# A change to a kernel

A Trainium2 kernel in raw Bass. Each change is traced through the code before it is run; then its result is given, and at the end why.

## The inputs

From the reference program:

~~~python
kernel_name = 'mk_early_fusion_d2_tok_img256_r4_02622d'
~~~

The reference program's inputs, by name, type and shape:

~~~text
x: float32 [8, 3, 64, 64]
txt: float32 [8, 77, 64]
L0_tok_ln1_g: float32 [192]
L0_tok_ln1_b: float32 [192]
L0_tok_W1: float32 [192, 64]
L0_tok_b1: float32 [64]
L0_tok_ln2_g: float32 [64]
L0_tok_ln2_b: float32 [64]
L0_tok_Wp1: float32 [64, 64]
L0_tok_bp1: float32 [64]
L0_tok_lnp_g: float32 [64]
L0_tok_lnp_b: float32 [64]
L0_tok_Wp2: float32 [64, 64]
L0_tok_bp2: float32 [64]
L0_attn_ln_g: float32 [64]
L0_attn_ln_b: float32 [64]
L0_attn_w_qkv: float32 [64, 768]
L0_attn_w_out: float32 [256, 64]
L0_attn_b_out: float32 [64]
L0_attn_res_kernel: float32 [8, 1, 33, 1]
L0_ffn_Wr: float32 [64, 8]
L0_ffn_br: float32 [8]
L0_ffn_ln_g: float32 [8, 64]
L0_ffn_ln_b: float32 [8, 64]
L0_ffn_W1: float32 [8, 64, 256]
L0_ffn_b1: float32 [8, 256]
L0_ffn_W2: float32 [8, 256, 64]
L0_ffn_b2: float32 [8, 64]
L1_attn_e: float32 [4, 512, 64]
L1_attn_p: float32 [512, 64]
L1_attn_ln_scale: float32 [64]
L1_attn_W_q: float32 [8, 64, 64]
L1_attn_W_k: float32 [8, 64, 64]
L1_attn_W_v: float32 [8, 64, 64]
L1_attn_W_o: float32 [64, 512]
L1_attn_gamma: float32 [1, 8, 1, 1]
L1_ffn_sW1: float32 [64, 64]
L1_ffn_sb1: float32 [64]
L1_ffn_sW2: float32 [64, 128]
L1_ffn_sb2: float32 [128]
L1_ffn_sW3: float32 [128, 64]
L1_ffn_sb3: float32 [64]
L1_ffn_eW1: float32 [4, 64, 128]
L1_ffn_eb1: float32 [4, 128]
L1_ffn_eW2: float32 [4, 128, 64]
L1_ffn_eb2: float32 [4, 64]
L1_ffn_eW3: float32 [4, 64, 64]
L1_ffn_eb3: float32 [4, 64]
L1_ffn_gW: float32 [64, 4]
L1_ffn_gb: float32 [4]
~~~

## The kernel

This version passes the check below. Parts that the changes do not touch are left out, as marked.

~~~python
from contextlib import ExitStack
import numpy as np
import concourse.bass as bass
from concourse import mybir
F32 = mybir.dt.float32
F32R = mybir.dt.float32r
ALU = mybir.AluOpType
ACT = mybir.ActivationFunctionType
AX = mybir.AxisListType
B = 8
D = 64
NI = 64
NX = 77
# ... lines 14 to 16 left out
PAD = -N % LM
GRP = (N + PAD) // LM
ZL = PAD // GRP
NL = LM - ZL + 1
U = NI + NX + 1
UT = U // 2
KP = 96
UL = U + KP
H = 8
DH = 32
SC = DH ** -0.5
# ... lines 28 to 40 left out
ROOT = float(np.sqrt(ZL))
C_ID, C_CEN, C_AVG, C_AVP, C_D, C_NS, C_IOTA, C_EPS, C_EPS2, C_DV, C_KW, C_II, C_SEL = (
    0, 128, 192, 320, 448, 539, 571, 579, 580, 581, 582, 584, 648)
C_W = 648 + E0 // 2 * 128
def shape_constants():
# ... lines 46 to 51 left out
    c[:NL, C_D:C_D + NL] = 1.0
    c[0, C_D:C_D + NL] = ROOT
# ... lines 54 to 58 left out
    c[:, C_DV] = 1.0
    c[0, C_DV] = ROOT
# ... lines 61 to 63 left out
    c[D:, C_II:C_II + D] = np.eye(D)
    for e in range(E0):
        for row in (e, 32 + e):
            c[row, C_SEL + e * D:C_SEL + (e + 1) * D] = 1.0
    return c
V_B1, V_G2, V_B2, V_BP1, V_GP, V_BP, V_BP2, V_GA, V_BA, V_BO, V_LS, V_SB1 = range(12)
V_FG, V_FB = 12, 20
V_W = 28
W_P1, W_P2, W_QKV, W_R, W_G, W_S1, W_S2, W_E1, W_Q, W_K, W_VT, W_OT, W_F1 = (
    0, 64, 128, 896, 904, 908, 972, 1100, 1612, 2124, 2636, 3148, 3660)
W_W = 3660 + E0 * EH
M_Q, M_VT, M_OT, M_F1 = W_Q - W_E1, W_VT - W_E1, W_OT - W_E1, W_F1 - W_E1
Y_S1, Y_S2, Y_E1, Y_Q, Y_K, Y_F1, Y_VO = 0, 64, 192, 704, 1216, 1728, 1728 + E0 * EH
Y_W = Y_VO + H * D
# ... lines 78 to 84 stand in the diff
         "f_hx", "f_res"]
LOOP3 = ["m_h", "m_g", "m_w", "m_wb", "m_y", "m_yw", "m_s"]
LOOP4 = ["d_x", "d_norm", "d_q2", "d_q", "d_k", "d_qa", "d_ka", "d_sq", "d_v", "d_vm", "d_s", "d_cl", "d_e", "d_pv", "d_half", "d_res"]
LOOP5 = ["g_l1", "g_s1", "g_h1", "g_l2", "g_s2", "g_h2", "g_gate", "g_gb", "g_l3", "g_yg", "g_ga", "g_hf", "g_fin", "g_os", "g_put"]
def program(nc, xpatch, txt, w1, ln1, vec, mat, wide, const, out):
    with ExitStack() as ctx:
        def sb(name, shape, dt=F32):
            return ctx.enter_context(nc.sbuf_tensor(name, shape, dt))
        sems = {}
        def sem(name):
            if name not in sems:
                sems[name] = nc.alloc_semaphore(name=name)
            return sems[name]
        def phase_over():
# ... lines 99 to 101 left out
        PS = ctx.enter_context(nc.psum_tensor("PS", [128, 8, 512], F32))
        CO = sb("CO", [128, C_W])
# ... lines 104 to 110 left out
        ident = CO[:, C_ID:C_ID + 128]
        NG = sb("NG", [128, H + 2])
        FB1 = sb("FB1", [128, 2 * E0])
        WU = sb("WU", [1, 1])
        WH = sb("WH", [128, Y_W], F32R)
        WL = sb("WL", [128, Y_W], F32R)
        SEL = sb("SEL", [128, E0 // 2 * 128], F32R)
        RC = sb("RC", [NL, 1])
        RCK = sb("RCK", [NL, 1])
        HT = sb("HT", [KP, B, NP])
        first = ExitStack()
        def fs(name, shape, dt=F32):
            return first.enter_context(nc.sbuf_tensor(name, shape, dt))
        TAP = fs("TAP", [128, HALO + 1, D])
        HU = fs("HU", [KP, B, U])
        XL = fs("XL", [D, B, U])
        HX = fs("HX", [D, B, U])
# ... lines 128 to 134 stand in the diff
        def at(i, n, k):
            return i * n + (k + 1)
        def started(eng, names):
            for name in names:
                eng.sem_inc(sem(name), 1)
        def nxt(i, o, n, k):
            return i * n + (o * n + k + 1)
        FREE = {"d_cl": 4, "d_e": 3, "d_pv": 3, "d_res": 1}
        def atb(name, i, o, n, k):
            return i * (2 * n) + (o * n + k + 1 + FREE.get(name, 0))
        def batches(eng, body):
            with eng.Fori(0, B // 2 - 1) as i:
                body(i, 0, True)
# ... lines 148 to 150 left out
        def warm(function):
            nc.scalar.activation(WU[:, :], CO[0:1, 0:1], function)
        def need(eng, *waits):
            for name, value in waits:
                eng.wait_ge(sem(name), value)
            eng.wait_ge(s_load, 16)
# ... lines 157 to 160 left out
        def ln_pe(pe, tag, src, ready, chunks, width, norms=1):
# ... lines 162 to 164 left out
            for c in range(chunks):
                o = c % 2 * D
                last = nc.tensor.matmul(PS[o:o + D, c // 2, 0:width], CO[0:KP, C_CEN:C_CEN + D], src(c),
# ... lines 168 to 170 left out
            for p in range(pairs):
                pe.wait_ge(sem(tag + "_squared"), p + 1)
                for g, first in enumerate(firsts):
                    k = 2 * (p * G + g)
                    last = nc.tensor.matmul(PS[0:size, 4, k:k + 2], LSQ[:, p, first:first + size],
                                            CO[:, C_AVG:C_AVG + 2 * D:D], start=True, stop=True)
            last.then_inc(sem(tag + "_var"), 1)
            for n in range(norms):
                for p in range(pairs):
# ... lines 180 to 182 left out
                    for g, first in enumerate(firsts):
                        k = 2 * (p * G + g)
                        last = nc.tensor.matmul(
                            PS[:, 4 + p, first:first + size],
                            LSW[0:size, n, k:k + 2, :].rearrange("p a d -> p (a d)"),
                            ident[0:size, 0:size], start=True, stop=True)
                    last.then_inc(sem(tag + "_spread"), 1)
        def ln_act(act, tag, chunks, width, twice):
# ... lines 191 to 197 left out
            for n, t in enumerate(twice):
                nc.scalar.activation(LST[0:size, n, 0:K], PS[0:size, 4, 0:K],
                                     ACT.Sqrt, scale=1.0 + EPS if t else 1.0,
                                     bias=col(CO, C_EPS2 if t else C_EPS, size)).then_inc(sem(tag + "_rooted"), 1)
            act.wait_ge(sem(tag + "_inv"), 1)
            for n in range(len(twice)):
                for p in range(chunks // 2):
                    k = slice(2 * p * len(firsts), 2 * (p + 1) * len(firsts))
                    m = 2 * len(firsts)
                    nc.scalar.copy(LSW[0:size, n, k, :], LST[0:size, n, k].unsqueeze(2).broadcast_to([size, m, D])
                                   ).then_inc(sem(tag + "_widened"), 1)
        def ln_dve(dve, tag, chunks, width, outs):
# ... lines 210 to 216 left out
            nc.vector.reciprocal(roots, roots).then_inc(sem(tag + "_inv"), 1)
            for n, dst in enumerate(outs):
                for p in range(pairs):
# ... lines 220 to 222 left out
                    for o in range(2):
                        half = slice(o * D, (o + 1) * D)
                        nc.vector.tensor_tensor(dst(2 * p + o), LCE[half, p, 0:width], PS[half, 4 + p, 0:width],
                                                ALU.mult).then_inc(sem(tag + "_done"), 1)
        def short_ln_pe(pe, tag, src, ready, chunks, width):
            pe.wait_ge(*ready)
            for c in range(chunks):
                o = c % 2 * D
                last = nc.tensor.matmul(PS[o:o + D, c // 2, 0:width], CO[0:KP, C_CEN:C_CEN + D], src(c),
# ... lines 232 to 234 left out
            for p in range(chunks // 2):
                pe.wait_ge(sem(tag + "_squared"), p + 1)
                nc.tensor.matmul(PS[:, 4 + p, 0:width], CO[:, C_AVG:C_AVG + 128], LSQ[:, p, 0:width],
                                 start=True, stop=True).then_inc(sem(tag + "_var"), 1)
        def short_ln_act(act, tag, chunks, width, twice):
# ... lines 240 to 243 left out
            for p in range(chunks // 2):
                act.wait_ge(sem(tag + "_var"), p + 1)
                for n, t in enumerate(twice):
                    nc.scalar.activation(LST[:, p, n, 0:width], PS[:, 4 + p, 0:width],
                                         ACT.Sqrt, scale=1.0 + EPS if t else 1.0,
                                         bias=col(CO, C_EPS2 if t else C_EPS)).then_inc(sem(tag + "_rooted"), 1)
        def short_ln_dve(dve, tag, chunks, width, outs):
            k = len(outs)
            for n, dst in enumerate(outs):
                for p in range(chunks // 2):
                    dve.wait_ge(sem(tag + "_rooted"), p * k + n + 1)
                    nc.vector.reciprocal(LST[:, p, n, 0:width],
                                         LST[:, p, n, 0:width]).then_inc(sem(tag + "_inv"), 1)
                    dve.wait_ge(sem(tag + "_inv"), n * (chunks // 2) + p + 1)
                    for o in range(2):
                        half = slice(o * D, (o + 1) * D)
                        nc.vector.tensor_tensor(dst(2 * p + o), PS[half, p, 0:width], LST[half, p, n, 0:width],
                                                ALU.mult).then_inc(sem(tag + "_done"), 1)
        S = ExitStack()
# ... lines 263 to 285 left out
        with nc.Block() as block:
            @block.sync
            def _(sp):
                sp.dma_start(XA0[:, :], xpatch[0:128, :]).then_inc(sem("patches"), 16)
                sp.dma_start(XA1[:, :], xpatch[128:PF, :]).then_inc(sem("patches"), 16)
                sp.dma_start(CO[:, 0:C_SEL], const[:, 0:C_SEL]).then_inc(sem("patches"), 16)
                sp.dma_start(G1A[:, :], ln1[0:128, :]).then_inc(s_load, 16)
                sp.dma_start(G1B[:, :], ln1[128:PF, :]).then_inc(s_load, 16)
                sp.dma_start(W1A[:, :], w1[0:128, :]).then_inc(s_load, 16)
                sp.dma_start(W1B[:, :], w1[128:PF, :]).then_inc(s_load, 16)
                sp.dma_start(VE[:, :], vec).then_inc(s_load, 16)
                sp.dma_start(CO[:, C_SEL:C_W], const[:, C_SEL:C_W]).then_inc(s_load, 16)
                sp.dma_start(HU[0:D, :, NI:NI + NX], txt.rearrange("f (b n) -> f b n", b=B)).then_inc(s_load, 16)
                sp.wait_ge(sem("seq_built"), 2)
                flat = XC[:, :, :].rearrange("p b w -> p (b w)")
                sp.dma_start(flat[D:128, 0:B * CW - 1], flat[0:D, 1:B * CW]).then_inc(sem("seq_shift"), 16)
                sp.wait_ge(sem("seq_shift"), 16)
            @block.scalar
            def _(act):
# ... lines 305 to 312 left out
                nc.scalar.activation(XS[:, :], PS[:, 1, :], ACT.Sqrt, bias=col(CO, C_EPS)).then_inc(sem("p_std"), 1)
# ... lines 314 to 329 left out
                nc.scalar.mul(XAP[0:D, :, U + 1:U + NL], XAP[0:D, :, U + 1:U + NL], 1.0 / GRP).then_inc(sem("pooled"), 1)
            @block.gpsimd
            def _(pool):
                for k, pad in enumerate((TK[D:KP, :], HU[D:KP, :, :], HU[0:D, :, U - 1:U], XC[:, :, :],
# ... lines 334 to 336 left out
                    nc.gpsimd.memset(pad, 0.0).then_inc(sem("zeroed"), 1)
                    pool.wait_ge(sem("zeroed"), k + 1)
                pool.wait_ge(sem("wides"), 16)
                for t in range(2):
                    wo = WI[:, X_WO + t * D:X_WO + (t + 1) * D].unsqueeze(1).broadcast_to([128, TAPS, D])
                    kd = WI[:, X_KD + t * TAPS:X_KD + (t + 1) * TAPS].unsqueeze(2).broadcast_to([128, TAPS, D])
                    nc.gpsimd.tensor_tensor(WOK[:, t, 0:TAPS * D].rearrange("p (k o) -> p k o", o=D),
                                            wo, kd, ALU.mult).then_inc(sem("wok"), 1)
# ... lines 345 to 348 left out
                for o in range(0, 2 * E0, 4):
                    nc.gpsimd.tensor_tensor(MF[:, o * 128:(o + 4) * 128].rearrange("p (e n) -> p e n", e=2),
                                            MB[:, M_F1 + o * 128:M_F1 + (o + 4) * 128].rearrange("p (e n) -> p e n", e=2), VE[:, V_FG + o // 2:V_FG + o // 2 + 2].unsqueeze(2)
                                            .broadcast_to([128, 2, EH]), ALU.mult)
                nc.gpsimd.tensor_scalar(MB[:, M_Q:M_Q + 2 * H * D], MB[:, M_Q:M_Q + 2 * H * D],
                                        VE[:, V_LS:V_LS + 1], None, ALU.mult).then_inc(sem("wqk"), 1)
                for k, (y, w, n) in enumerate(((Y_S1, MA[:, W_S1:W_E1], Y_E1), (Y_E1, MB[:, 0:Y_F1 - Y_E1], Y_F1 - Y_E1),
# ... lines 356 to 367 left out
            def _(pe):
                pe.wait_ge(sem("patches"), 48)
                avp = CO[:, C_AVP:C_AVP + 128]
# ... lines 371 to 387 left out
                short_ln_pe(pe, "a", lambda c: HU[:, 2 * c:2 * c + 2, :].rearrange("p b n -> p (b n)"), (sem("stream"), 1), 4, 2 * U)
# ... lines 389 to 410 left out
            def _(dve):
# ... lines 412 to 416 left out
                v.reciprocal(XQ0[:, :], XS[:, :]).then_inc(sem("p_rstd"), 1)
                dve.wait_ge(sem("p_rstd"), 1)
                v.tensor_tensor(XA0[:, :], XC0[:, :], XQ0[:, :], ALU.mult).then_inc(sem("p_norm"), 1)
                v.tensor_tensor(XA1[:, :], XC1[:, :], XQ0[0:D, :], ALU.mult).then_inc(sem("p_norm"), 1)
                dve.wait_ge(sem("p_norm"), 2)
                dve.wait_ge(s_load, 16 * 7)
                v.tensor_scalar(XC0[:, :], XA0[:, :], G1A[:, 0:1], G1A[:, 1:2], ALU.mult, ALU.add).then_inc(sem("p_aff"), 1)
                v.tensor_scalar(XC1[:, :], XA1[:, :], G1B[:, 0:1], G1B[:, 1:2], ALU.mult, ALU.add).then_inc(sem("p_aff"), 1)
# ... lines 425 to 428 left out
                v.tensor_scalar(TN[:, :], TN[:, :], VE[0:D, V_G2:V_G2 + 1], VE[0:D, V_B2:V_B2 + 1], ALU.mult, ALU.add
# ... lines 430 to 434 left out
                v.tensor_scalar(XA1[:, :], TN[:, :], VE[0:D, V_GP:V_GP + 1], VE[0:D, V_BP:V_BP + 1], ALU.mult, ALU.add
# ... lines 436 to 441 left out
                short_ln_dve(dve, "a", 4, 2 * U, [lambda c: flat(XL, c), lambda c: flat(HX, c)])
                dve.wait_ge(sem("a_done"), 8)
                v.tensor_scalar(XAP[0:D, :, 0:U - 1], HX[:, :, 0:U - 1], VE[0:D, V_GA:V_GA + 1], VE[0:D, V_BA:V_BA + 1],
                                ALU.mult, ALU.add).then_inc(sem("a_in"), 1)
                dve.wait_ge(sem("a_in"), 1)
                dve.wait_ge(sem("zeroed"), FILL_XC)
                v.tensor_copy(XC[0:D, :, HALO:HALO + COPIES * NI].rearrange("p b (r n) -> p b r n", r=COPIES),
                              XAP[0:D, :, 0:NI].unsqueeze(2).broadcast_to([D, B, COPIES, NI])).then_inc(sem("seq_built"), 1)
                v.tensor_copy(XC[0:D, :, HALO + COPIES * NI:HALO + N], XAP[0:D, :, NI:NI + NX]).then_inc(sem("seq_built"), 1)
                dve.wait_ge(sem("seq_built"), 2)
                first = GRP - PAD % GRP
                v.tensor_reduce(XAP[0:D, :, U + 1:U + 2], XC[0:D, :, HALO:HALO + first], AX.X, ALU.add
                                ).then_inc(sem("pool_raw"), 1)
                v.tensor_reduce(XAP[0:D, :, U + 2:U + NL],
                                XC[0:D, :, HALO + first:HALO + N].rearrange("p b (j t) -> p b j t", t=GRP),
                                AX.X, ALU.add).then_inc(sem("pool_raw"), 1)
# ... lines 458 to 461 left out
                v.tensor_scalar(NG[:, :], WI[:, X_GAM:X_GAM + H + 2], -1.0, None, ALU.mult)
# ... lines 463 to 465 left out
        S = ExitStack()
        XS = ts("XS_", [KP, UL])
        XW = ts("XW", [128, CW])
        QM = ts("QM", [128, 2, UL])
        KM = ts("KM", [128, 2, 4, UL])
        VU = ts("VU", [KP, 2, H * DH])
        AS = ts("AS", [KP, 2, H, SW])
        M3 = ts("M3", [NL, H])
        E3 = ts("E3", [KP, H, U])
# ... lines 475 to 478 left out
        P1 = ts("P1", [KP, 2 * H, NL])
        Z1 = ts("Z1", [UT, 3, 2 * H])
        PT = ts("PT", [KP, 2, H, U])
        ST = ts("ST", [KP, H, SW])
        TA = ts("TA", [KP, H, SW])
        TX = ts("TX", [KP, H, SW])
        TD = ts("TD", [NL, H, SW])
        UU = ts("UU", [KP, H, DH])
        OO = ts("OO", [128, 2, U])
        pads = [AS[D:KP, :, :, :]] + [x[D:KP, :, :] for x in (E3, P1, ST, TA, TX, UU)] + [
            P3[D:KP, :, :, :], VU[D:KP, :, :], PT[D:KP, :, :, :], KM[:, :, :, :]]
        short = ExitStack()
        def ss(name, shape):
# ... lines 492 to 601 stand in the diff
        short.close()
        HALVES = 2 * ITERS
        TAPS_AT = (0, 3, 2, 2, 1, 1, 1, 1, 0, 4, 0, 2)
        assert sum(TAPS_AT) == HALO + 1
        heads4 = lambda x: x.rearrange("p (g n) -> p g n", g=4)
        SMALL = slice(NL, SW)
        with nc.Block() as block:
            @block.sync
            def _(sp):
                started(sp, LOOP2)
                sp.sem_inc(sem("f_started"), 1)
            @block.tensor
            def _(pe):
                def front(i, o, k):
                    a = o % 2
                    if k == 0:
                        need(pe, ("f_x", atb("f_x", i, o, 1, 1)), ("f_pt", atb("f_pt", i, o, 3, 0)))
                        for j in range(4):
                            last = nc.tensor.matmul(PS[:, j // 2, (j % 2) * UL:(j % 2 + 1) * UL],
# ... lines 621 to 630 left out
                    elif k in (2, 3):
                        for u in (2 * k - 4, 2 * k - 3):
# ... lines 633 to 639 left out
                            nc.tensor.matmul(PS[0:KP, u % 3, 0:2 * U].rearrange("p (g n) -> p g n", g=2),
                                             QM[:, u // 2, U:UL], KM[:, u // 2, u % 2 * 2:u % 2 * 2 + 2, 0:U],
                                             start=True, stop=True).then_inc(sem("f_s3"), 1)
                    elif k in (4, 5):
                        for u in (2 * k - 8, 2 * k - 7):
# ... lines 645 to 648 left out
                            nc.tensor.matmul(PS[0:UT, (u + 1) % 3, 0:4 * KP].rearrange("p (g n) -> p g n", g=4),
                                             QM[:, u // 2, u % 2 * UT:(u % 2 + 1) * UT], KM[:, u // 2, :, U:UL],
                                             start=True, stop=True).then_inc(sem("f_s1"), 1)
                    elif k in (6, 7):
                        for u in (2 * k - 12, 2 * k - 11):
# ... lines 654 to 657 left out
                            for g in range(2):
                                for t in range(2):
                                    c = (2 * g + t) * KP
                                    last = nc.tensor.transpose(PS[0:UT, (u + 2) % 3, c:c + KP],
                                                               E3[:, 2 * u + g, t * UT:(t + 1) * UT], ident[0:KP, 0:KP])
# ... lines 663 to 670 left out
                    elif k in (10, 11):
                        for u in ((0, 1) if k == 10 else (2,)):
# ... lines 673 to 676 left out
                            for h in range(3 * u, min(3 * u + 3, H)):
                                for t in range(2):
                                    c = h % 3 * U + t * UT
                                    last = nc.tensor.transpose(PS[0:NL, (u + 1) % 3, c:c + KP], P1[:, 2 * h + t, :],
                                                               ident[0:KP, 0:KP])
# ... lines 682 to 695 left out
                def body(i, o, ahead):
# ... lines 697 to 724 left out
                    for h in range(H):
                        r, hh = h % 4, h // 4
                        last = nc.tensor.matmul(PS[32 * r:32 * r + 32, 6, hh * U:(hh + 1) * U], UU[:, h, :], PT[:, o, h, :],
# ... lines 728 to 730 left out
                    for t in range(2):
                        wo = WI[:, X_WO + t * D:X_WO + (t + 1) * D]
                        nc.tensor.matmul(PS[0:D, 3, 0:COPIES * NI], wo,
                                         OO[:, t, 0:NI].unsqueeze(1).broadcast_to([128, COPIES, NI]),
# ... lines 735 to 744 left out
            def _(act):
                def front(i, o, k):
# ... lines 747 to 756 left out
                    elif k in (2, 3):
                        for u in (2 * k - 4, 2 * k - 3):
                            need(act, ("f_nm3", atb("f_nm3", i, o, 4, u + 1)))
                            for g in range(2):
                                h = 2 * u + g
                                last = nc.scalar.activation(E3[0:NL, h, :], PS[0:NL, u % 3, g * U:(g + 1) * U], ACT.Exp,
                                                            scale=SC, bias=M3[:, h:h + 1], accum_out=Z3[:, 1, h:h + 1])
                            last.then_inc(sem("f_e3"), 1)
                    elif k in (6, 7):
                        if k == 6:
                            need(act, ("f_sub1", atb("f_sub1", i, o, 4, 4)))
                            nc.scalar.activation(E1_[:, :, :, :], E1_[:, :, :, :], ACT.Exp, scale=SC).then_inc(sem("f_e1"), 1)
# ... lines 769 to 772 left out
                    elif k in (10, 11):
                        for u in ((0, 1) if k == 10 else (2,)):
                            need(act, ("f_t1", atb("f_t1", i, o, 3, u + 1)))
                            n = min(3, H - 3 * u)
                            nc.scalar.copy(PT[0:NL, a, 3 * u:3 * u + n, :].rearrange("p g n -> p (g n)"),
                                           PS[0:NL, (u + 1) % 3, 0:n * U]).then_inc(sem("f_pt"), 1)
                def body(i, o, ahead):
# ... lines 780 to 797 left out
                    nc.scalar.copy(OO[:, :, :], PS[:, 6, 0:2 * U].rearrange("p (t n) -> p t n", t=2)).then_inc(sem("f_oo"), 1)
# ... lines 799 to 803 left out
            def _(pool):
                def front(i, o, k):
                    f = bass.ds(i * 2 + o, 1)
                    if k == 0:
                        need(pool, ("f_v", atb("f_v", i, o, 1, 0)))
                        nc.gpsimd.tensor_copy(XS[:, :], XAP[:, f, :].rearrange("p a n -> p (a n)")).then_inc(sem("f_x"), 1)
# ... lines 810 to 812 left out
                    elif k == 8:
                        need(pool, ("f_z1", atb("f_z1", i, o, 3, 3)), ("f_e10", atb("f_e10", i, o, 1, 1)))
                        nc.gpsimd.tensor_tensor(P1[0:UT, :, :], E1_[:, :, :, :].rearrange("p h t n -> p (h t) n"),
                                                Z1[:, 2, :].unsqueeze(2).broadcast_to([UT, 2 * H, NL]),
                                                ALU.mult).then_inc(sem("f_p1"), 1)
# ... lines 818 to 836 left out
            def _(dve):
                v = nc.vector
                def front(i, o, k):
# ... lines 840 to 846 left out
                    elif k == 1:
                        need(dve, ("f_v", atb("f_v", i, o, 1, 1)))
                        v.tensor_tensor(VU[0:UT, :, :], PS[0:UT, 2, :].rearrange("p (t n) -> p t n", t=2),
                                        CO[0:UT, C_KW:C_KW + 2].unsqueeze(2).broadcast_to([UT, 2, H * DH]),
                                        ALU.mult).then_inc(sem("f_vu"), 1)
                    elif k in (2, 3):
                        for u in (2 * k - 4, 2 * k - 3):
                            s3 = PS[0:NL, u % 3, 0:2 * U].rearrange("p (g n) -> p g n", g=2)
                            top = M3[:, 2 * u:2 * u + 2]
                            need(dve, ("f_s3", atb("f_s3", i, o, 4, u + 1)))
                            v.tensor_reduce(top, s3, AX.X, ALU.max).then_inc(sem("f_m3"), 1)
                            need(dve, ("f_m3", atb("f_m3", i, o, 4, u + 1)))
                            v.tensor_scalar(top, top, -SC, None, ALU.mult).then_inc(sem("f_nm3"), 1)
                    elif k in (4, 5):
                        for u in (2 * k - 8, 2 * k - 7):
                            s1 = PS[0:UT, (u + 1) % 3, 0:4 * KP].rearrange("p (g n) -> p g n", g=4)[:, :, 0:NL]
                            need(dve, ("f_s1", atb("f_s1", i, o, 4, u + 1)))
                            v.tensor_reduce(M1[:, u, :], s1, AX.X, ALU.max).then_inc(sem("f_mm1"), 1)
# ... lines 865 to 868 left out
                    elif k == 6:
                        e1 = E1_[:, :, :, :].rearrange("p h t n -> p (h t) n")
                        need(dve, ("f_e1", atb("f_e1", i, o, 1, 1)))
                        v.tensor_reduce(Z1[:, 0, :], e1, AX.X, ALU.add).then_inc(sem("f_z1"), 1)
                        need(dve, ("f_z1", atb("f_z1", i, o, 3, 1)))
                        v.scalar_tensor_tensor(out=Z1[:, 1, :], in0=e1[:, :, 0], scalar=float(ZL - 1), in1=Z1[:, 0, :],
                                               op0=ALU.mult, op1=ALU.add).then_inc(sem("f_z1"), 1)
                    elif k == 7:
                        e1 = E1_[:, :, :, :].rearrange("p h t n -> p (h t) n")
                        need(dve, ("f_z1", atb("f_z1", i, o, 3, 2)))
                        v.reciprocal(Z1[:, 2, :], Z1[:, 1, :]).then_inc(sem("f_z1"), 1)
                        v.tensor_scalar(e1[:, :, 0], e1[:, :, 0], ROOT, None, ALU.mult).then_inc(sem("f_e10"), 1)
                        need(dve, ("f_e3", atb("f_e3", i, o, 4, 4)))
                        v.tensor_reduce(Z3[:, 0, :], E3[0:NL, :, 0:NI], AX.X, ALU.add).then_inc(sem("f_z3"), 1)
                    elif k == 8:
                        need(dve, ("f_z3", atb("f_z3", i, o, 4, 1)))
                        v.scalar_tensor_tensor(out=Z3[:, 2, :], in0=Z3[:, 0, :], scalar=float(COPIES - 1), in1=Z3[:, 1, :],
                                               op0=ALU.mult, op1=ALU.add).then_inc(sem("f_z3"), 1)
                        need(dve, ("f_z3", atb("f_z3", i, o, 4, 2)))
                        v.scalar_tensor_tensor(out=Z3[:, 3, :], in0=E3[0:NL, :, U - 1], scalar=float(PAD - 1), in1=Z3[:, 2, :],
                                               op0=ALU.mult, op1=ALU.add).then_inc(sem("f_z3"), 1)
                    elif k == 9:
                        need(dve, ("f_z3", atb("f_z3", i, o, 4, 3)))
                        v.reciprocal(Z3[:, 0, :], Z3[:, 3, :]).then_inc(sem("f_z3"), 1)
# ... lines 893 to 896 left out
                        v.tensor_tensor(AS[0:NL, a, :, SMALL], PS[0:NL, 0, 0:H * DH].rearrange("p (g n) -> p g n", g=H),
                                        Z3[:, 2, :].unsqueeze(2).broadcast_to([NL, H, DH]), ALU.mult).then_inc(sem("f_w0"), 1)
                def body(i, o, ahead):
                    kappa = 1.0
                    for it in range(ITERS):
                        c0 = NL if it == ITERS - 1 else 0
                        for q in range(2):
                            need(dve, ("f_ta", atb("f_ta", i, o, HALVES, 2 * it + q + 1)))
                            v.scalar_tensor_tensor(out=TX[0:NL, 4 * q:4 * q + 4, c0:SW], in0=ST[0:NL, 4 * q:4 * q + 4, c0:SW],
                                                   scalar=7.0 * 15.0 / 13.0, in1=TA[0:NL, 4 * q:4 * q + 4, c0:SW],
                                                   op0=ALU.mult, op1=ALU.subtract).then_inc(sem("f_tx"), 1)
                        if ahead:
                            front(i, o + 1, 2 * it)
                        for q in range(2):
                            need(dve, ("f_m2", atb("f_m2", i, o, HALVES, 2 * it + q + 1)),
                                 ("f_td", atb("f_td", i, o, HALVES, 2 * it + q + 1)))
                            v.scalar_tensor_tensor(
# ... lines 914 to 916 left out
                                op0=ALU.mult, op1=ALU.add).then_inc(sem("f_st"), 1)
# ... lines 918 to 961 left out
        def router_act(act, tag, n, gates):
            act.wait_ge(sem(tag + "_sub"), 1)
            nc.scalar.activation(RE[:, :, 0:n], RD[:, :, 0:n], ACT.Exp).then_inc(sem(tag + "_exp"), 1)
            if gates:
                act.wait_ge(sem(tag + "_gsub"), 1)
                nc.scalar.activation(RE[:, :, 0:n], RD[:, :, 0:n], ACT.Exp).then_inc(sem(tag + "_gexp"), 1)
# ... lines 968 to 972 left out
        def router_dve(dve, tag, bias, n, gates):
# ... lines 974 to 988 left out
            top = RM[:, 0, :]
            for k, hot in enumerate((O1, O2)):
# ... lines 991 to 994 left out
                if k == 0:
                    step(v.scalar_tensor_tensor(out=L, in0=hot, scalar=-1e30, in1=L, op0=ALU.mult, op1=ALU.add))
                    step(v.tensor_reduce(RM[:, 2, :], L, AX.X, ALU.max))
                    top = RM[:, 2, :]
# ... lines 999 to 1009 left out
            v.tensor_tensor(WR[:, :, 0:n], T, wide(RM[:, 2, :]), ALU.mult).then_inc(sem(tag + "_w"), 1)
# ... lines 1011 to 1024 left out
        RM = sb("RM", [TT, 3, B * NT])
# ... lines 1026 to 1033 left out
            def _(pe):
                ln_pe(pe, "b", lambda c: chunk(HT, c, KP), (s_load, 16), NCH, CH, norms=2)
                router_pe(pe, "r", MA[0:D, W_R:W_R + E0], E0, sem("b_done"))
                router_turn(pe, "r", E0)
            @block.gpsimd
            def _(pool):
                nc.gpsimd.memset(WT[:, :, :].bitcast(F32), 0.0).then_inc(sem("clear"), 1)
                pool.wait_ge(sem("clear"), 1)
                nc.gpsimd.memset(XM[:, B, :].bitcast(F32), 0.0).then_inc(sem("clear"), 1)
                pool.wait_ge(sem("clear"), 2)
                split_pool(pool, "b", XN, lambda c: NCH + c + 1)
            @block.scalar
            def _(act):
                ln_act(act, "b", NCH, CH, [False, True])
                act.wait_ge(sem("clear"), 1)
                router_act(act, "r", E0, False)
            @block.vector
            def _(dve):
                ln_dve(dve, "b", NCH, CH, [lambda c: chunk(XR, c), lambda c: chunk(XN, c)])
                router_dve(dve, "r", WI[0:TT, X_BR:X_BR + E0], E0, False)
# ... lines 1054 to 1056 left out
        S = ExitStack()
# ... lines 1058 to 1063 left out
        with nc.Block() as block:
            @block.sync
            def _(sp):
                started(sp, LOOP3)
                sp.sem_inc(sem("m_y"), PAIRS)
                sp.sem_inc(sem("m_started"), 1)
# ... lines 1070 to 1100 left out
            def _(act):
                warm(ACT.Gelu)
                with act.Fori(0, B) as i:
                    for j in range(2 * E0):
                        need(act, ("m_h", at(i, 2 * E0, j + 1)), ("m_y", y_at(i, j // 4 + 1 - PAIRS)))
                        nc.scalar.activation(GE[:, j, :], PS[:, j % AHEAD, 0:NP], ACT.Gelu, bias=FB1[:, j:j + 1]
                                             ).then_inc(sem("m_g"), 1)
            @block.vector
            def _(dve):
                v = nc.vector
                with dve.Fori(0, B) as i:
                    for q in range(PAIRS):
                        need(dve, ("m_w", at(i, PAIRS, q + 1)))
                        v.tensor_copy(WB[:, q % 2, :], PS[:, 6 + q % 2, 0:NP]).then_inc(sem("m_wb"), 1)
                        need(dve, ("m_wb", at(i, PAIRS, q + 1)), ("m_y", y_at(i, q + 1)), ("m_s", at(i, 3, 0 if q < 2 else 1)))
                        v.scalar_tensor_tensor(out=YW[:, q, :], in0=PS[:, 4 + q % 2, 0:NP],
                                               scalar=WI[:, X_B2 + q:X_B2 + q + 1], in1=WB[:, q % 2, :],
                                               op0=ALU.add, op1=ALU.mult).then_inc(sem("m_yw"), 1)
            @block.gpsimd
            def _(pool):
                with pool.Fori(0, B) as i:
                    for o in range(2):
                        need(pool, ("m_yw", at(i, PAIRS, 2 * o + 2)), ("m_s", at(i, 3, 0)))
                        nc.gpsimd.tensor_tensor(YS[:, o, :], YW[:, 2 * o, :], YW[:, 2 * o + 1, :], ALU.add
                                                ).then_inc(sem("m_s"), 1)
                    need(pool, ("m_s", at(i, 3, 2)))
                    nc.gpsimd.tensor_tensor(YA[:, i, :], YS[:, 0, :], YS[:, 1, :], ALU.add).then_inc(sem("m_s"), 1)
        phase_over()
        S.close()
        S = ExitStack()
# ... lines 1131 to 1142 left out
            def _(pe):
                for c in range(NCH):
                    if c >= 2:
                        pe.wait_ge(sem("halves_in"), c - 1)
                    nc.tensor.matmul(PS[0:D, 6 + c % 2, 0:CH], CO[:, C_II:C_II + D], chunk(YA, c, 128),
                                     start=True, stop=True).then_inc(sem("halves"), 1)
                ln_pe(pe, "c", lambda c: chunk(HT, c, KP), (sem("halves_in"), NCH), NCH, CH)
            @block.gpsimd
            def _(pool):
                for k, (rows, value) in enumerate(((XK[:, :].bitcast(F32), 0.0), (KA[D:128, :, :, :], 0.25))):
                    nc.gpsimd.memset(rows, value).then_inc(sem("c_fill"), 1)
                    pool.wait_ge(sem("c_fill"), k + 1)
            @block.scalar
            def _(act):
                ln_act(act, "c", NCH, CH, [True])
                for c in range(NCH):
                    act.wait_ge(sem("c_done"), c + 1)
                    nc.scalar.copy(chunk(XM, c), chunk(XN, c)).then_inc(sem("c_high"), 1)
            @block.vector
            def _(dve):
                for c in range(NCH):
                    dve.wait_ge(sem("halves"), c + 1)
                    nc.vector.tensor_tensor(chunk(HT, c), PS[0:D, 6 + c % 2, 0:CH], chunk(HT, c), ALU.add
                                            ).then_inc(sem("halves_in"), 1)
                ln_dve(dve, "c", NCH, CH, [lambda c: chunk(XN, c)])
                for c in range(NCH):
                    dve.wait_ge(sem("c_high"), c + 1)
                    nc.vector.tensor_tensor(XM[D:128, :, :].rearrange("p b n -> p (b n)")[:, CH * c:CH * (c + 1)],
                                            chunk(XN, c), chunk(XM, c), ALU.subtract)
# ... lines 1172 to 1175 left out
        with nc.Block() as block:
            @block.sync
            def _(sp):
                started(sp, LOOP4)
                for name, count in FREE.items():
                    sp.sem_inc(sem(name), count)
                sp.sem_inc(sem("d_started"), 1)
            @block.gpsimd
            def _(pool):
                pool.wait_ge(sem("d_started"), 1)
                def batch(i, o):
                    a = o % 2
                    need(pool, ("d_v", atb("d_v", i, o, 3, 0)), ("d_q2", atb("d_q2", i, o, PAIRS, 0)))
                    nc.gpsimd.tensor_copy(XK[:, 0:N], XM[:, bass.ds(i * 2 + o, 1), 0:N].rearrange("p a n -> p (a n)")
                                          ).then_inc(sem("d_x"), 1)
                    for p in range(PAIRS):
                        need(pool, ("d_qa", atb("d_qa", i, o, PAIRS, p + 1)), ("d_x", atb("d_x", i, o, 1, 1)))
                        q = QR[0:D, a, 2 * p:2 * p + 2, :]
                        nc.gpsimd.tensor_tensor(QR[D:128, a, 2 * p:2 * p + 2, :], q, q, ALU.mult).then_inc(sem("d_q2"), 1)
                with pool.Fori(0, B // 2) as i:
                    batch(i, 0)
                    batch(i, 1)
            @block.tensor
            def _(pe):
# ... lines 1200 to 1240 left out
                def scores(i, o, u):
                    a = o % 2
                    if u == 0:
                        need(pe, ("d_ka", atb("d_ka", i, o, PAIRS, PAIRS)), ("d_q2", atb("d_q2", i, o, PAIRS, PAIRS)))
                    for t in range(2):
                        bank = 1 + (2 * UN * a + 2 * u + t) % 4
                        need(pe, ("d_cl", atb("d_cl", i, o, 2 * UN, 2 * u + t - 3)))
                        if u < H:
                            last = nc.tensor.matmul(PS[:, bank, 0:NP], KA[:, a, u, t * 128:(t + 1) * 128],
                                                    QR[:, a, u, :], start=True, stop=True)
                        else:
                            for r in range(4):
                                last = nc.tensor.matmul(PS[32 * r:32 * r + 32, bank, 0:NP],
                                                        KA[:, a, 4 * t + r, 256:288], QR[:, a, 4 * t + r, :],
                                                        start=True, stop=True)
                        last.then_inc(sem("d_s"), 1)
# ... lines 1257 to 1279 left out
            def _(act):
# ... lines 1281 to 1292 left out
                def exps(i, o, u):
                    need(act, ("d_cl", atb("d_cl", i, o, 2 * UN, 2 * u + 2)), ("d_pv", atb("d_pv", i, o, UN, u - 2)))
                    if u < H:
                        nc.scalar.activation(EX[:, u % 3, :, :], CL[:, u % 3, :, :], ACT.Exp,
                                             scale=NG[:, u:u + 1]).then_inc(sem("d_e"), 1)
                    else:
                        nc.scalar.activation(EX[:, u % 3, 0, :], CL[:, u % 3, 0, :], ACT.Exp, scale=NG[:, H:H + 1])
                        nc.scalar.activation(EX[:, u % 3, 1, :], CL[:, u % 3, 1, :], ACT.Exp,
                                             scale=NG[:, H + 1:H + 2]).then_inc(sem("d_e"), 1)
# ... lines 1302 to 1370 left out
            def _(pe):
                ln_pe(pe, "d", lambda c: chunk(HT, c, KP), (s_load, 16), NCH, CH)
                router_pe(pe, "g", MA[0:D, W_G:W_G + E1], E1, sem("d_done"))
                router_turn(pe, "g", E1)
            @block.gpsimd
            def _(pool):
                split_pool(pool, "d", XR, lambda c: c + 1)
            @block.scalar
            def _(act):
                ln_act(act, "d", NCH, CH, [False])
                router_act(act, "g", E1, True)
            @block.vector
            def _(dve):
                ln_dve(dve, "d", NCH, CH, [lambda c: chunk(XR, c)])
                router_dve(dve, "g", WI[0:TT, X_GB:X_GB + E1], E1, True)
        phase_over()
        S = ExitStack()
# ... lines 1388 to 1396 left out
        with nc.Block() as block:
            @block.sync
            def _(sp):
                started(sp, LOOP5)
                sp.sem_inc(sem("g_started"), 1)
                with sp.Fori(0, B) as i:
                    need(sp, ("g_os", at(i, 1, 1)))
                    sp.dma_start(out[bass.ds(i, 1), 0:2 * TT, :].rearrange("b (t p) d -> p (b t) d", p=TT),
                                 OS[:, 0:2, :]).then_inc(sem("g_put"), 16)
                    sp.dma_start(out[bass.ds(i, 1), 2 * TT:N, :].rearrange("b p d -> p (b d)"), OS[0:N - 2 * TT, 2, :]
                                 ).then_inc(sem("g_put"), 16)
                sp.wait_ge(sem("g_put"), 32 * B + 1)
            @block.gpsimd
            def _(pool):
                for k, pad in enumerate((S1[D:KP, :], HF[D:KP, :])):
                    nc.gpsimd.memset(pad, 0.0).then_inc(sem("g_pad"), 1)
                    pool.wait_ge(sem("g_pad"), k + 1)
                with pool.Fori(0, B) as i:
                    need(pool, ("g_fin", at(i, 1, 0)))
                    nc.gpsimd.tensor_tensor(HF[0:D, :], HT[0:D, i, :], WI[0:D, X_SB3:X_SB3 + 1].broadcast_to([D, NP]),
                                            ALU.add).then_inc(sem("g_hf"), 1)
                    need(pool, ("g_yg", at(i, 2, 2)))
                    nc.gpsimd.tensor_tensor(GA[:, :], YG[:, 0, :], YG[:, 1, :], ALU.add).then_inc(sem("g_ga"), 1)
# ... lines 1420 to 1505 left out
            def _(dve):
# ... lines 1507 to 1516 left out
                def gated(i):
                    for q in range(2):
                        need(dve, ("g_l3", at(i, 2, q + 1)), ("g_gb", at(i, 2, q + 1)), ("g_ga", at(i, 1, 0)))
                        v.scalar_tensor_tensor(out=YG[:, q, :], in0=PS[:, 5 + q, 0:NP],
                                               scalar=WI[:, X_EB3 + q:X_EB3 + q + 1], in1=GB[:, q, :],
                                               op0=ALU.add, op1=ALU.mult).then_inc(sem("g_yg"), 1)
# ... lines 1523 to 1582 left out
~~~

## The check

Each version is built for the chip and then run in the instruction-level simulator with its race detector on. The run must end, and the outputs must be finite and agree with the reference within bounds. A version can fail by a data race, a semaphore race, a deadlock, NaN or inf, wrong values, a read of memory that it has not written, or a refusal by the build. The simulator fills memory that was never written with NaN and refuses most reads of bytes that still belong to an earlier tile.

## Change 1, to the kernel above

~~~diff
--- before.py
+++ after.py
@@ -78,7 +78,6 @@
 X_B1, X_SB2, X_EB1, X_EB2, X_GAM, X_GAR, X_BR, X_GB, X_KD, X_S3, X_E2, X_E3, X_WVT, X_WO, X_F2, X_B2, X_SB3, X_EB3 = (
     0, 16, 17, 21, 23, 31, 33, 41, 45, 111, 175, 431, 687, 943, 1071, 2095, 2099, 2100)
 X_W = 2102
-LOOP1 = ["n_proj", "n_qk", "n_score", "n_max", "n_sub", "n_exp", "n_z", "n_e0", "n_a", "n_cs", "n_c1", "n_cm"]
 LOOP2 = ["f_x", "f_xw", "f_as", "f_pq", "f_pk", "f_v", "f_s3", "f_s1", "f_t3", "f_w", "f_t1", "f_q", "f_ka", "f_kd",
          "f_vu", "f_m3", "f_nm3", "f_mm1", "f_sub1", "f_e3", "f_e1", "f_p3", "f_z3", "f_r3", "f_w0", "f_z1", "f_e10",
          "f_p1", "f_pt", "f_m0", "f_y0", "f_m1", "f_m2", "f_ta", "f_tx", "f_td", "f_st", "f_u", "f_o", "f_oo", "f_out",
@@ -128,7 +127,6 @@
         XAP = fs("XAP", [KP, B, UL])
         XC = fs("XC", [128, B, CW])
         AA = fs("AA", [KP, B, H, NL])
-        CM = fs("CM", [NL, B, H])
         s_load = sem("loaded")
         def col(t, c, p=128, n=1):
             return t[0:p, c:c + n]
@@ -492,110 +490,129 @@
             return short.enter_context(nc.sbuf_tensor(name, shape, F32))
         QL = ss("QL", [128, 4, KP])
         DD = ss("DD", [NL, H, NL])
-        EE = ss("EE", [NL, H, NL])
+        EE = ss("EE", [NL, 2, H, NL])
         MX = ss("MX", [NL, H])
-        MX2 = ss("MX2", [NL, 2, H])
-        ZZ = ss("ZZ", [NL, 4, H])
+        ZZ = ss("ZZ", [NL, 3, H])
+        ZR = ss("ZR", [NL, 2, H])
+        CX = ss("CX", [NL, 3])
+        CG = ss("CG", [NL, NL])
+        ON = ss("ON", [NL, NL])
+        SUMS, TOPS = 5, 6
         with nc.Block() as block:
-            @block.sync
-            def _(sp):
-                started(sp, LOOP1)
-                sp.sem_inc(sem("n_cm"), 1)
-                sp.sem_inc(sem("n_started"), 1)
             @block.gpsimd
             def _(pool):
-                for k, pad in enumerate(pads):
-                    nc.gpsimd.memset(pad, 0.0).then_inc(sem("n_pad"), 1)
-                    pool.wait_ge(sem("n_pad"), k + 1)
+                nc.gpsimd.memset(ON[:, :], 1.0).then_inc(sem("n_ones"), 1)
+                pool.wait_ge(sem("n_ones"), 1)
+                for i in range(B):
+                    pool.wait_ge(sem("n_zr"), i + 1)
+                    pool.wait_ge(sem("n_e0"), i + 1)
+                    nc.gpsimd.tensor_tensor(AA[0:NL, i, :, :], EE[:, i % 2, :, :],
+                                            ZR[:, i % 2, :].unsqueeze(2).broadcast_to([NL, H, NL]),
+                                            ALU.mult).then_inc(sem("n_a"), 1)
+                    for k in range(i + 3 if i else 0, i + 4):
+                        pool.wait_ge(sem("n_a"), i + 1)
+                        pool.wait_ge(sem("n_pad"), k)
+                        nc.gpsimd.memset(pads[k], 0.0).then_inc(sem("n_pad"), 1)
+                    pool.wait_ge(sem("n_pad"), i + 4)
             @block.tensor
             def _(pe):
-                def proj(i, o):
-                    need(pe, ("n_qk", nxt(i, o, 1, 0)))
+                def proj(i):
+                    if i:
+                        pe.wait_ge(sem("n_qk"), i)
                     for j in range(4):
                         last = nc.tensor.matmul(PS[:, 0, j * KP:(j + 1) * KP],
                                                 MA[0:KP, W_QKV + j * 128:W_QKV + (j + 1) * 128],
-                                                XAP[:, bass.ds(i + o, 1), U:UL].rearrange("p a n -> p (a n)"),
-                                                start=True, stop=True)
+                                                XAP[:, i, U:UL], start=True, stop=True)
                     last.then_inc(sem("n_proj"), 1)
                 def scores(i):
-                    need(pe, ("n_qk", at(i, 1, 1)), ("n_sub", at(i, 1, 0)))
+                    pe.wait_ge(sem("n_qk"), i + 1)
+                    if i:
+                        pe.wait_ge(sem("n_sub"), i)
                     for h in range(H):
                         r, hh = h % 4, h // 4
                         last = nc.tensor.matmul(PS[0:KP, 1 + r, hh * KP:(hh + 1) * KP],
                                                 QL[32 * r:32 * r + 32, hh, :], QL[32 * r:32 * r + 32, 2 + hh, :],
                                                 start=True, stop=True)
                     last.then_inc(sem("n_score"), 1)
-                pe.wait_ge(sem("n_started"), 1)
-                proj(0, 0)
-                with pe.Fori(0, B - 1) as i:
+                def sums(i):
+                    pe.wait_ge(sem("n_a"), i + 1)
+                    for h in range(H):
+                        c = i * H + h
+                        last = nc.tensor.matmul(PS[0:NL, SUMS, c:c + 1], AA[:, i, h, :], CO[0:KP, C_DV:C_DV + 1],
+                                                start=True, stop=True)
+                    last.then_inc(sem("n_sums"), 1)
+                proj(0)
+                for i in range(B):
                     scores(i)
-                    proj(i, 1)
-                scores(B - 1)
-                pe.wait_ge(sem("n_sub"), B + 1)
-                with pe.Fori(0, B // 2) as i:
-                    for o in range(2):
-                        need(pe, ("n_a", i * 2 + (o + 2)), ("n_cm", at(i, 2, o)))
-                        for q in range(2):
-                            last = nc.tensor.matmul(PS[0:NL, 4 + 2 * o + q, 0:4 * NL], CO[0:KP, C_D:C_D + NL],
-                                                    AA[:, bass.ds(i * 2 + o, 1), 4 * q:4 * q + 4, :].rearrange("p a h n -> p (a h n)"),
-                                                    start=True, stop=True)
-                        last.then_inc(sem("n_cs"), 1)
+                    if i + 1 < B:
+                        proj(i + 1)
+                    if i >= 2:
+                        sums(i - 2)
+                sums(B - 2)
+                sums(B - 1)
+                pe.wait_ge(sem("n_diag"), 1)
+                pe.wait_ge(sem("n_ones"), 1)
+                nc.tensor.matmul(PS[0:NL, TOPS, 0:NL], ON[:, :], CG[:, :], start=True, stop=True).then_inc(sem("n_tops"), 1)
             @block.scalar
             def _(act):
                 warm(ACT.Exp)
-                def copied(i, o):
-                    need(act, ("n_proj", nxt(i, o, 1, 1)))
+                def copied(i):
+                    act.wait_ge(sem("n_proj"), i + 1)
                     nc.scalar.copy(QL[:, :, :], PS[:, 0, 0:4 * KP].rearrange("p (j n) -> p j n", j=4)
                                    ).then_inc(sem("n_qk"), 1)
-                def exps(i):
-                    need(act, ("n_sub", at(i, 1, 1)), ("n_a", at(i, 1, 0)))
-                    nc.scalar.activation(EE[:, :, :], DD[:, :, :], ACT.Exp, scale=SC).then_inc(sem("n_exp"), 1)
-                act.wait_ge(sem("n_started"), 1)
-                copied(0, 0)
-                with act.Fori(0, B - 1) as i:
-                    copied(i, 1)
-                    exps(i)
-                exps(B - 1)
+                copied(0)
+                for i in range(B):
+                    if i + 1 < B:
+                        copied(i + 1)
+                    act.wait_ge(sem("n_sub"), i + 1)
+                    if i >= 2:
+                        act.wait_ge(sem("n_a"), i - 1)
+                    nc.scalar.activation(EE[:, i % 2, :, :], DD[:, :, :], ACT.Exp, scale=SC).then_inc(sem("n_exp"), 1)
             @block.vector
             def _(dve):
                 v = nc.vector
                 score = PS[0:NL, 1:5, 0:2 * KP].rearrange("p r (k n) -> p r k n", k=2)[:, :, :, 0:NL]
-                with dve.Fori(0, B) as i:
-                    need(dve, ("n_score", at(i, 1, 1)))
+                def shifted(i):
+                    dve.wait_ge(sem("n_score"), i + 1)
                     v.tensor_reduce(MX[:, :].rearrange("p (k r) -> p r k", k=2), score, AX.X, ALU.max
                                     ).then_inc(sem("n_max"), 1)
-                    need(dve, ("n_max", at(i, 1, 1)), ("n_exp", at(i, 1, 0)))
+                    dve.wait_ge(sem("n_max"), i + 1)
+                    if i:
+                        dve.wait_ge(sem("n_exp"), i)
                     v.tensor_tensor(DD[:, :, :].rearrange("p (k r) n -> p r k n", k=2), score,
                                     MX[:, :].rearrange("p (k r) -> p r k", k=2).unsqueeze(3).broadcast_to([NL, 4, 2, NL]),
                                     ALU.subtract).then_inc(sem("n_sub"), 1)
-                    need(dve, ("n_exp", at(i, 1, 1)))
-                    v.tensor_reduce(ZZ[:, 0, :], EE[:, :, :], AX.X, ALU.add).then_inc(sem("n_z"), 1)
-                    need(dve, ("n_z", at(i, 4, 1)))
-                    v.scalar_tensor_tensor(out=ZZ[:, 1, :], in0=EE[:, :, 0], scalar=float(ZL - 1), in1=ZZ[:, 0, :],
+                def summed(i):
+                    e = EE[:, i % 2, :, :]
+                    dve.wait_ge(sem("n_exp"), i + 1)
+                    v.tensor_reduce(ZZ[:, 0, :], e, AX.X, ALU.add).then_inc(sem("n_z"), 1)
+                    dve.wait_ge(sem("n_z"), 3 * i + 1)
+                    v.scalar_tensor_tensor(out=ZZ[:, 1, :], in0=e[:, :, 0], scalar=float(ZL - 1), in1=ZZ[:, 0, :],
                                            op0=ALU.mult, op1=ALU.add).then_inc(sem("n_z"), 1)
-                    need(dve, ("n_z", at(i, 4, 2)))
+                    dve.wait_ge(sem("n_z"), 3 * i + 2)
                     v.reciprocal(ZZ[:, 2, :], ZZ[:, 1, :]).then_inc(sem("n_z"), 1)
-                    v.tensor_scalar(EE[:, :, 0], EE[:, :, 0], ROOT, None, ALU.mult).then_inc(sem("n_e0"), 1)
-                    need(dve, ("n_z", at(i, 4, 3)))
-                    v.tensor_scalar(ZZ[:, 3, :], ZZ[:, 2, :], CO[0:NL, C_DV:C_DV + 1], None, ALU.mult
-                                    ).then_inc(sem("n_z"), 1)
-                    need(dve, ("n_z", at(i, 4, 4)), ("n_e0", at(i, 1, 1)))
-                    v.tensor_tensor(AA[0:NL, i, :, :], EE[:, :, :], ZZ[:, 3, :].unsqueeze(2).broadcast_to([NL, H, NL]),
-                                    ALU.mult).then_inc(sem("n_a"), 1)
-                with dve.Fori(0, B // 2) as i:
-                    for o in range(2):
-                        need(dve, ("n_cs", at(i, 2, o + 1)))
-                        sums = PS[0:NL, 4 + 2 * o:6 + 2 * o, 0:4 * NL].rearrange("p q (k n) -> p q k n", k=4)
-                        top = MX2[:, o, :].rearrange("p (q k) -> p q k", k=4)
-                        v.tensor_reduce(top, sums[:, :, :, 1:NL], AX.X, ALU.max).then_inc(sem("n_c1"), 1)
-                        need(dve, ("n_c1", at(i, 2, o + 1)))
-                        v.scalar_tensor_tensor(out=CM[:, bass.ds(i * 2 + o, 1), :].rearrange("p a (q k) -> p q (a k)", k=4),
-                                               in0=sums[:, :, :, 0], scalar=1.0 / ROOT, in1=top,
-                                               op0=ALU.mult, op1=ALU.max).then_inc(sem("n_cm"), 1)
-                dve.wait_ge(sem("n_cm"), B + 2)
-                v.tensor_reduce(MX2[:, 0, 0:1], CM[:, :, :], AX.XY, ALU.max).then_inc(sem("n_top"), 1)
+                    v.tensor_scalar(e[:, :, 0], e[:, :, 0], ROOT, None, ALU.mult).then_inc(sem("n_e0"), 1)
+                    dve.wait_ge(sem("n_z"), 3 * i + 3)
+                    if i >= 2:
+                        dve.wait_ge(sem("n_a"), i - 1)
+                    v.tensor_scalar(ZR[:, i % 2, :], ZZ[:, 2, :], CO[0:NL, C_DV:C_DV + 1], None, ALU.mult
+                                    ).then_inc(sem("n_zr"), 1)
+                v.reciprocal(CX[:, 0:1], CO[0:NL, C_DV:C_DV + 1]).then_inc(sem("n_dv"), 1)
+                shifted(0)
+                for i in range(B):
+                    if i + 1 < B:
+                        shifted(i + 1)
+                    summed(i)
+                dve.wait_ge(sem("n_sums"), B)
+                v.tensor_reduce(CX[:, 1:2], PS[0:NL, SUMS, 0:B * H], AX.X, ALU.max).then_inc(sem("n_top"), 1)
+                dve.wait_ge(sem("n_dv"), 1)
                 dve.wait_ge(sem("n_top"), 1)
-                v.reciprocal(RC[:, :], MX2[:, 0, 0:1]).then_inc(sem("n_rc"), 1)
+                v.tensor_scalar(CG[:, :], ident[0:NL, 0:NL], CX[:, 1:2], CX[:, 0:1], ALU.mult, ALU.mult
+                                ).then_inc(sem("n_diag"), 1)
+                dve.wait_ge(sem("n_tops"), 1)
+                v.tensor_reduce(CX[:, 2:3], PS[0:NL, TOPS, 0:NL], AX.X, ALU.max).then_inc(sem("n_top"), 1)
+                dve.wait_ge(sem("n_top"), 2)
+                v.reciprocal(RC[:, :], CX[:, 2:3]).then_inc(sem("n_rc"), 1)
                 dve.wait_ge(sem("n_rc"), 1)
                 v.tensor_scalar(RCK[:, :], RC[:, :], (13.0 / 4.0) ** ITERS, None, ALU.mult)
         phase_over()
~~~

### Trace

1. Hunks in order.
   - `LOOP1` is deleted.
   - `CM` leaves the `first` scope.
   - Buffers: `EE` gains a 2-deep axis, `ZZ` shrinks to 3 rows, `MX2` goes, and `ZR`, `CX`, `CG`, `ON` arrive. Banks `SUMS`=5 and `TOPS`=6 are named.
   - The sync body goes, and with it the +1 seeds of the `n_` semaphores.
   - Pool fills `ON`, writes `AA`, and zeroes `pads` between batches.
   - PE is unrolled over 8 batches and gains `sums` and one `TOPS` matmul.
   - ACT is unrolled.
   - DVE is split into `shifted` and `summed`, with a new tail producing `RC`.

2. Shapes. `C_D:C_D + NL` ends where `C_NS` starts if packed, so 539 − 448 gives NL = 91. Also U = 142, KP = 96, UL = 238, B = H = 8. `pads` has 1 + 6 + 4 = 11 entries.

3. Do the semaphore counts survive the loss of the seeds?
   - Old waits used `at`, which carries a +1. The new ones are literal from zero.
   - `n_proj` and `n_qk`: `proj(0)` has no wait; `proj(i+1)` waits `n_qk` ≥ i+1; `copied(i)` waits `n_proj` ≥ i+1.
   - `n_z` rises 3 per batch. The waits are 3i+1, 3i+2, 3i+3, each for the last issued instruction that raises `n_z`.
   - `n_a`, `n_sub`, `n_exp`, `n_zr` and `n_e0` rise once per batch from one engine each.
   - `n_top` has two increments, the second behind `n_tops`, which depends on the first. The counts agree.

4. Does the pad loop cover its list? For i = 0, k runs 0..3; i = 1 gives k = 4; i = 7 gives k = 10. Each memset waits `n_pad` ≥ k, and i = 7 ends on `n_pad` ≥ 11. All eleven are zeroed inside this block. The wait for 0 at k = 0 is trivially true.

5. Deadlock. Order at i = 0:
   - PE does `proj(0)`, `scores(0)` (needs `n_qk` 1), `proj(1)`. ACT does `copied(0)`, `copied(1)`, then exp 0 (needs `n_sub` 1).
   - DVE does `shifted(0)`, then `shifted(1)`, which needs `n_score` 2 and `n_exp` 1. `scores(1)` needs `n_qk` 2 and `n_sub` 1, both reachable.
   - Middle, i = 4: PE runs `scores(4)`, `proj(5)`, `sums(2)`. `sums(2)` wants `n_a` 3, from Pool batch 2, which wants `summed(2)`. DVE issues that after `shifted(3)`, which needs only `scores(3)`. Exp 4 wants `n_a` 3 as well.
   - Last: i = 7 does `scores(7)` and `sums(5)`, then `sums(6)` and `sums(7)`. `n_sums` reaches 8, DVE makes `CG`, PE passes `n_diag`, and DVE passes `n_tops`. `n_ones` was raised at Pool's start. No cycle appears.

6. Can `EE[:, i % 2]` be overwritten early? Exp 2 writes slot 0 after `n_a` ≥ 1. Pool's batch 0 waited `n_zr` 1 and `n_e0` 1. `n_zr` 1 follows DVE's wait `n_z` ≥ 3, so the sum and the scalar op have read the slot. Exp 7 needs `n_a` 6, covering batch 5 in slot 1. Within one batch, the ROOT scaling of `e[:, :, 0]` is issued after `n_z` ≥ 3i+2, when both readers of the unscaled column are done. Pool sees the scaled column through `n_e0`.

7. `ZR[:, i % 2]`: from i = 2 the writer waits `n_a` ≥ i−1, so Pool has read batch i−2. `DD`: `shifted(i)` waits `n_exp` ≥ i before the subtract, and exp i waits `n_sub` ≥ i+1. `MX`: the next max waits `n_score`, whose matmuls waited the previous `n_sub`, hence the previous reader of `MX`.

8. Is `ZZ[:, 2, :]` safe now that nothing on DVE waits `n_zr`? The `ZR` op of batch i reads it; the reciprocal of batch i+1 rewrites it. Between them the same queue issues the reduce and the `scalar_tensor_tensor` of batch i+1, and DVE waits both (`n_z` 3i+4 and 3i+5). The Trainium skill's VectorE page calls this engine strict FIFO and says an instruction does not start until the pipe has emptied; its stale cases are reads after writes, not this direction. The old reader has finished before the reciprocal is issued.

9. `QL`: `copied(i+1)` overwrites it while `scores(i)` may still read it. It waits `n_proj` ≥ i+2, raised by matmuls queued after `scores(i)`. The Trainium skill's TensorE page states that MATMULs start and complete in program order, so those reads are over.

10. PSUM banks. Bank 0 alternates `proj` and `copied` through `n_qk`/`n_proj`. Banks 1–4 are rewritten after `n_sub` ≥ i. The max reader is complete by then because the subtract waited `n_max`. Bank 5 is written only by PE until `n_sums` 8, then read by DVE. Bank 6 is written once and read after `n_tops`. Each `sums` matmul fills one column c = 8i + h, 0..63, with `start=True`. Clearing written-bits does not disturb finished columns' data, and none accumulates. All 64 columns × 91 partitions are written before the read.

11. Who writes `AA` rows 91..95? Pool writes `AA[0:NL, i]`; the stationary operand takes all 96 rows. The removed column-sum matmul also read all 96, so the earlier zeroing serves both; its exact line is left out. Pool operands are all SBUF, and a stride-0 broadcast is an ordinary access pattern.

12. Is the global maximum the same number?
   - Old: column sums weighted ROOT on row 0 (`c[0, C_D...] = ROOT`), column 0 scaled by 1/ROOT, then a max over all.
   - New: `AA` as stationary times `C_DV` gives sum over p of AA[p,n]·dv[p] on partition n. `c[0, C_DV] = ROOT` and 1.0 elsewhere, the same weights, and rows past 90 meet zeros.
   - `CX[:, 0:1]` is 1/dv, so partition 0 gets 1/ROOT and the rest 1.
   - `CG` is the diagonal of scaled maxima. Ones-transposed times `CG` puts entry n in column n on every partition, and the final max is over positive values. `RC` receives the reciprocal on all 91 partitions, as before.
   - The `AA` factor is still the reciprocal times `C_DV`.

13. `CG`'s inputs: `n_dv` and `n_top` are both waited, and the two pointer scalars are both fp32. `ON` is complete by `n_ones`. `RC` and `RCK` keep their waits.

14. Space: `EE` +2912 B, `CG` and `ON` +728, `CX` +12, `ZZ` −32, while `ZR` and `MX2` cancel; about 3.6 KB in the second scope, `CM` −256 elsewhere. The total cannot be formed from the printed lines. No printed line uses `CM` or `LOOP1` again.

15. Weighing: no fault was found. The riskiest new access is ACT's rewrite of `EE[:, i % 2]` against Pool's product, closed by `act.wait_ge(sem("n_a"), i - 1)`. The remaining doubt is SBUF space and the hidden lines. The forecast is a pass.

Verdict before the run: it passes the check (chance of passing: 88 in 100).

### Result

The version passed the check. It also gave the right result on a Trainium2 chip.

## Why change 1 passed

A near version failed with a data race:

~~~text
RaceCondition: Serialization hazard (Pool instruction with Q7 core 4 writing SBUF partitions 64-79 then Pool instruction with Q7 core 0 writing SBUF partitions 64-79): the earlier instruction is Pool instruction #34 and engine Pool is only synchronized with Pool instructions through #32 when the current instruction issues; two Q7 cores both reading, or both writing, the same 16 SBUF partitions at the same time can corrupt data and hang the Pool engine (seen on trn2 hardware). Make the Pool engine wait for the earlier instruction's completion before it issues the current one.
Earlier instruction:
[cut]
~~~

From that version to this one:

~~~diff
--- before.py
+++ after.py
@@ -503,4 +503,5 @@
             def _(pool):
                 nc.gpsimd.memset(ON[:, :], 1.0).then_inc(sem("n_ones"), 1)
+                pool.wait_ge(sem("n_ones"), 1)
                 for i in range(B):
                     pool.wait_ge(sem("n_zr"), i + 1)
@@ -509,6 +510,9 @@
                                             ZR[:, i % 2, :].unsqueeze(2).broadcast_to([NL, H, NL]),
                                             ALU.mult).then_inc(sem("n_a"), 1)
-                    for pad in pads[i + 3:i + 4] if i else pads[:4]:
-                        nc.gpsimd.memset(pad, 0.0).then_inc(sem("n_pad"), 1)
+                    for k in range(i + 3 if i else 0, i + 4):
+                        pool.wait_ge(sem("n_a"), i + 1)
+                        pool.wait_ge(sem("n_pad"), k)
+                        nc.gpsimd.memset(pads[k], 0.0).then_inc(sem("n_pad"), 1)
+                    pool.wait_ge(sem("n_pad"), i + 4)
             @block.tensor
             def _(pe):
~~~

The place most easily broken is the Pool queue, where compute instructions with different start partitions now follow each other. `ON[:, :]` and `AA[0:NL, i, :, :]` start at partition 0, while pads such as `AS[D:KP, :, :, :]` start at 64. Counted from the operand's start, core 0 writes 64-79 for such a pad, and core 4 writes 64-79 for an operand starting at 0 that reaches those partitions. The rule comes from the message: two Q7 cores writing the same 16 partitions need a wait for the earlier instruction's completion; the GPSIMD page adds that consecutive Pool instructions are no barrier between cores.

The near version issued the memsets straight after the product, with no wait on Pool's own work. Its message names core 4, then core 0, both writing 64-79. The pair is likely a batch's product into `AA[0:NL, i, :, :]` and the first pad memset after it; the text naming the instructions is cut.

Here `pool.wait_ge(sem("n_a"), i + 1)` holds each memset behind the product, `pool.wait_ge(sem("n_pad"), k)` behind the previous memset, and `pool.wait_ge(sem("n_pad"), i + 4)` holds the next product behind the last one. The `KM[:, :, :, :]` pad, starting at 0, comes last and is held the same way. `pool.wait_ge(sem("n_ones"), 1)` orders the `ON` fill before the first product.

The trace in hindsight. The forecast was right. No step tested the decisive hazard. Step 4 lists the memsets and their `n_pad` waits but treats them only as coverage of the list, and step 11 checks Pool's operands for memory and access pattern, not for which cores touch which partitions. Step 15 names "ACT's rewrite of `EE[:, i % 2]`" as the riskiest access; that one is closed by its quoted wait, but the near version's run puts the risk on Pool's own back-to-back writes. The recounts hold: NL = 91, 11 pads, `n_pad` 11 at i = 7, 64 columns, and 2912, 728, 12 and −32 B in step 14. Step 5 is wrong in one clause: `shifted(3)` does not need only `scores(3)`, since its subtract also waits `n_exp` ≥ 3; exp 2 waits `n_sub` 3 and `n_a` 1, both reachable earlier, so there is still no cycle. Step 8 misreads its source: the VectorE page does not say strict FIFO, and it lets an instruction that is not held start before the pipe has emptied; the conclusion stands on DVE's queue order and the two quoted `n_z` waits. Step 11 rested on the left-out zeroing of `AA` rows 91 to 95, and step 14 on an unformed space total; the pass settles both for build and simulator, and the chip gave the right result.

To carry over. When a change puts Pool compute instructions with different start partitions next to each other, map each operand's partitions to Q7 cores from its own start, and check that Pool waits for the earlier instruction's completion wherever two cores meet on the same 16 partitions.
